# A change to a kernel

A Trainium2 kernel in Tile. Each change is traced through the code before it is run; then its result is given, and at the end why.

## The inputs

From the reference program:

~~~python
kernel_name = 'mk_pixart_resid_d1_seqx_r4_b2ca75'
~~~

The reference program's inputs, by name, type and shape:

~~~text
x: float32 [2, 1024, 256]
cond_1024: float32 [2, 256]
ctx_1024: float32 [2, 77, 256]
L0_xcond_attn1_wq: float32 [256, 1024]
L0_xcond_attn1_wk: float32 [256, 1024]
L0_xcond_attn1_wv: float32 [256, 1024]
L0_xcond_attn1_wo: float32 [1024, 256]
L0_xcond_attn1_bo: float32 [256]
L0_xcond_attn2_wq: float32 [256, 1024]
L0_xcond_attn2_wk: float32 [256, 1024]
L0_xcond_attn2_wv: float32 [256, 1024]
L0_xcond_attn2_wo: float32 [1024, 256]
L0_xcond_attn2_bo: float32 [256]
L0_xcond_ff_w1: float32 [256, 2048]
L0_xcond_ff_b1: float32 [2048]
L0_xcond_ff_w2: float32 [1024, 256]
L0_xcond_ff_b2: float32 [256]
L0_xcond_norm1_w: float32 [256, 512]
L0_xcond_norm1_b: float32 [512]
L0_xcond_norm2_w: float32 [256, 512]
L0_xcond_norm2_b: float32 [512]
L0_xcond_norm3_w: float32 [256, 512]
L0_xcond_norm3_b: float32 [512]
L0_ffn_w1: float32 [1024, 256]
L0_ffn_b1: float32 [1024]
L0_ffn_w2: float32 [256, 1024]
L0_ffn_b2: float32 [256]
~~~

## The kernel

This version passes the check below. Parts that the changes do not touch are left out, as marked.

~~~python
from contextlib import ExitStack
import concourse.bass as bass
import concourse.tile as tile
from concourse import mybir
from concourse.masks import make_identity
from concourse._compat import with_exitstack
FP = mybir.dt.float32
BF = mybir.dt.bfloat16
AF = mybir.ActivationFunctionType
ALU = mybir.AluOpType
AX = mybir.AxisListType
ET = mybir.EngineType
P = 128
B, S, D = 2, 1024, 256
CTX = 77
H, DH = 16, 64
NP = H // 2
INNER = H * DH
DFF = 4 * D
F = 1024
NT = B * S // P
TB = S // P
DC = D // P
EPS = 1e-5
QSCALE = 1.0 / DH ** 0.5
MAGIC = 12582912.0
@with_exitstack
def block_kernel(ctx: ExitStack, tc: tile.TileContext, a: dict, out: bass.AP):
    nc = tc.nc
    PSUM = bass.MemoryType.PSUM
    def g(name):
        return a["L0_" + name]
    ps2 = ctx.enter_context(tc.tile_pool(name="ps2", bufs=2, space=PSUM))
    small_banks = ExitStack()
    def small_pools():
        nonlocal small_banks
        small_banks = ctx.enter_context(ExitStack())
        return [
            small_banks.enter_context(tc.tile_pool(name=n, bufs=2, space=PSUM))
            for n in ("pst", "psa")
        ]
    pst, psa = small_pools()
    def two_banks(name):
        return ps2.tile([P, 1024], FP, tag="s", name=name)
    def bank_t(shape=(P, 512), dt=FP, name="t"):
        return pst.tile(list(shape), dt, tag="t", name=name)
# ... lines 47 to 137 stand in the diff
    def stats(src, blocks):
        n = len(blocks)
        st = small.tile([P, n, 6], FP, tag="st", name="st")
        mv = small.tile([P, n, 2], FP, tag="mv", name="mv")
        rstd = small.tile([P, n], FP, tag="rstd", name="rstd")
        for i, t in enumerate(blocks):
            nc.vector.bn_stats(st[:, i, :], src[:, t, :])
            nc.vector.bn_aggr(mv[:, i, :], st[:, i, :])
        nc.vector.tensor_scalar_add(rstd, mv[:, :, 1], EPS)
        rsqrt(rstd, rstd)
        return mv, rstd
    def normed(dst, src, mv, rstd, i):
        nc.vector.tensor_scalar(
            dst, src, mv[:, i, 0:1], rstd[:, i : i + 1], ALU.subtract, ALU.mult
        )
    def adaln(n, b, xnpool):
        blocks = list(range(b * TB, (b + 1) * TB))
        mv, rstd = stats(r_sb, blocks)
        hT = hpool.tile([P, DC, S], FP, tag="hT", name=f"h{n}T_{b}")
        for half in range(2):
            xn = xnpool.tile([P, 4, D], FP, tag="xn", name=f"xn_{n}_{b}_{half}")
            for i in range(4):
                k = 4 * half + i
                normed(xn[:, i, :], r_sb[:, blocks[k], :], mv, rstd, k)
            for c in range(DC):
                pt = bank_t(name="pt_ln")
                for i in range(4):
                    nc.tensor.transpose(
                        pt[:, i * P : (i + 1) * P], xn[:, i, c * P : (c + 1) * P], ident
                    )
                nc.scalar.activation(
                    hT[:, c, half * 512 : (half + 1) * 512],
                    pt,
                    AF.Identity,
                    bias=scsh[:, n, 1, c, b : b + 1],
                    scale=scsh[:, n, 0, c, b : b + 1],
                )
        return hT
# ... lines 176 to 213 stand in the diff
                )
            o = held[at][:, half * 512 : (half + 1) * 512]
            if which == "q":
                nc.scalar.mul(o, pp, QSCALE)
            else:
                nc.scalar.copy(o, pp)
        def values(b, grp, t):
            if t == 0:
                vs[b, grp] = p2.tile([P, TB, 2 * P], FP, tag="v", name="v")
            pp = piece_bank("pv1")
            for i in range(2):
                for c in range(DC):
# ... lines 226 to 232 stand in the diff
            nc.scalar.copy(
                vs[b, grp][:, t : t + 2, :], pp.rearrange("p (t d) -> p t d", d=256)
            )
        def back_to_tokens(b, grp, t):
            aT = aTs[b, grp]
            po = piece_bank("po")
            for i in range(2):
                for pp in range(2):
# ... lines 241 to 247 stand in the diff
            rv = r_sb[:, b * TB + t : b * TB + t + 2, :]
            nc.vector.tensor_tensor(rv, po.rearrange("p (t d) -> p t d", d=D), rv, ALU.add)
        def place(u):
            return u // (2 * NP), u // 2 % NP, u % 2
        def scores(u, kb):
            b, pair, qh = place(u)
            sc = two_banks("sc")
            for j in range(2):
                rows = slice(j * DH, (j + 1) * DH)
                nc.tensor.matmul(
                    sc[:, j * 512 : (j + 1) * 512],
                    lhsT=kTs[b, pair][rows, kb * P : (kb + 1) * P],
                    rhs=qTs[b, pair][rows, qh * 512 : (qh + 1) * 512],
                    start=True,
                    stop=True,
                )
            sT[u, kb] = p3.tile([P, 1024], FP, tag="sT", name="sT")
            return sc
        def running_max(u, kb, sc):
            if kb == 1:
                maccs[u] = p2.tile([P, 1024], FP, tag="macc", name="macc")
            if kb:
                old = sT[u, 0] if kb == 1 else maccs[u]
                nc.vector.tensor_tensor(maccs[u], old, sc, ALU.max)
        def max_transposed(u):
            mt = two_banks("mt")
            for i in range(8):
                at = slice(i * P, (i + 1) * P)
                nc.tensor.transpose(mt[:, at], maccs[u][:, at], ident)
            mcols[u] = small.tile([P, 8], FP, tag="mcol", name="mcol")
            nc.vector.tensor_reduce(
                mcols[u], mt.rearrange("q (n k) -> q n k", k=P), AX.X, ALU.max
            )
            del maccs[u]
        def max_everywhere(u):
            mbs[u] = psx.tile([P, 1024], FP, tag="mb", name="mb")
            for i in range(8):
                nc.tensor.transpose(
                    mbs[u][:, i * P : (i + 1) * P],
                    mcols[u][:, i : i + 1].to_broadcast([P, P]),
                    ident,
                )
        def shifted(u, kb):
            nc.vector.tensor_tensor(sT[u, kb], sT[u, kb], mbs[u], ALU.subtract)
# ... lines 292 to 297 stand in the diff
                old = sT[u, 0] if kb == 1 else paccs[u]
                nc.gpsimd.tensor_tensor(paccs[u], old, t, ALU.add)
        def times_v(u, kb):
            b, pair, qh = place(u)
            if kb == 0:
                pavs[u] = psx.tile([P, 512], FP, tag="av", name="pav")
            for j in range(2):
                at = pair % 2 * P + j * DH
                nc.tensor.matmul(
                    pavs[u][j * DH : (j + 1) * DH, :],
                    lhsT=vs[b, pair // 2][:, kb, at : at + DH],
                    rhs=sT[u, kb][:, j * 512 : (j + 1) * 512],
                    start=(kb == 0),
                    stop=(kb == TB - 1),
                )
            del sT[u, kb]
        def home(u):
            b, pair, qh = place(u)
            return aTs[b, pair // 2][:, pair % 2, qh * 512 : (qh + 1) * 512]
        def evacuated(u):
            b, pair, qh = place(u)
# ... lines 319 to 355 stand in the diff
                nc.scalar.copy(sT[v, kb], sc)
            v = slot // SLOTS - 1 if q else slot // SLOTS - 2
            old = [(v, 2 * ((q - 1) % SLOTS) + i) for i in range(2)] if 0 <= v < NU else []
            for at in old:
                shifted(*at)
                exponential(*at)
            for v, kb, sc in new:
                running_max(v, kb, sc)
# ... lines 364 to 384 stand in the diff
    wq2 = load_in("xcond_attn2_wq")
    wo2 = load_out("xcond_attn2_wo")
    ffw1 = []
    for c in range(DC):
        t = wring2.tile([P, 2 * DFF], FP, tag="w", name=f"ffw1_{c}")
        nc.sync.dma_start(out=t, in_=g("xcond_ff_w1")[c * P : (c + 1) * P, :])
        ffw1.append(t)
    ffw2 = wring2.tile([P, DFF // P, D], FP, tag="w", name="ffw2")
    nc.sync.dma_start(out=ffw2, in_=g("xcond_ff_w2").rearrange("(c p) n -> p c n", p=P))
    w1raw = wring.tile([P, F // P, D], FP, tag="w", name="w1raw")
    nc.sync.dma_start(out=w1raw, in_=g("ffn_w1").rearrange("(c p) d -> p c d", p=P))
    w2raw = wring.tile([P, DC, F], FP, tag="w", name="w2raw")
    nc.sync.dma_start(out=w2raw, in_=g("ffn_w2").rearrange("(c p) f -> p c f", p=P))
    h2T = []
    with tc.tile_pool(name="cross1", bufs=1) as c1, tc.tile_pool(name="cross2", bufs=2) as c2:
        cT = c1.tile([P, DC, B, CTX], FP, name="cT")
        for b in range(B):
            pt = bank_t(name="pt_c")
            for c in range(DC):
                nc.tensor.transpose(
                    pt[:, c * P : c * P + CTX], ctx_sb[:, b, c * P : (c + 1) * P], ident[:CTX, :CTX]
                )
            nc.vector.tensor_copy(
                cT[:, :, b, :], pt[:, : DC * P].rearrange("p (c k) -> p c k", k=P)[:, :, :CTX]
            )
        k2T = c1.tile([P, NP, B, CTX], FP, name="k2T")
        for pair in range(NP):
            pp = bank_a("pk2")
            for c in range(DC):
                nc.tensor.matmul(
                    pp[:, : B * CTX],
                    lhsT=wk2[:, c, pair * P : (pair + 1) * P],
                    rhs=cT[:, c, :, :].rearrange("p b k -> p (b k)"),
                    start=(c == 0),
                    stop=(c == DC - 1),
                )
            nc.vector.tensor_copy(
                k2T[:, pair, :, :].rearrange("p b k -> p (b k)"), pp[:, : B * CTX]
            )
        v2 = c1.tile([CTX, B, INNER], FP, name="v2")
        for b in range(B):
            for half in range(2):
                pp = bank_a("pv2")
                for c in range(DC):
                    nc.tensor.matmul(
                        pp[:CTX, :],
                        lhsT=cT[:, c, b, :],
                        rhs=wv2[:, c, half * 512 : (half + 1) * 512],
                        start=(c == 0),
                        stop=(c == DC - 1),
                    )
                nc.vector.tensor_copy(v2[:, b, half * 512 : (half + 1) * 512], pp[:CTX, :])
        for b in range(B):
            h2T.append(adaln(1, b, xnpool))
            add_row(r_sb, b, bo2)
        def cross_softmax(q2T, b, j, q0):
            rows = slice(j * DH, (j + 1) * DH)
            sc = two_banks("sc2")
            for pair in range(NP):
                nc.tensor.matmul(
                    sc[:, pair * P : pair * P + CTX],
                    lhsT=q2T[rows, pair, q0 : q0 + P],
                    rhs=k2T[rows, pair, b, :],
                    start=True,
                    stop=True,
                )
            sv = sc.rearrange("p (h k) -> p h k", k=P)[:, :, :CTX]
            m = small.tile([P, NP], FP, tag="m8", name="m8", bufs=3)
            nc.vector.tensor_reduce(m, sv, AX.X, ALU.max)
            pr = c2.tile([P, NP, CTX], FP, tag="pr2", name="pr2", bufs=3)
            nc.vector.tensor_tensor(
                pr, sv, m.unsqueeze(2).to_broadcast([P, NP, CTX]), ALU.subtract
            )
            nc.scalar.activation(pr, pr, AF.Exp)
            tot = small.tile([P, NP], FP, tag="t8", name="t8", bufs=3)
            nc.vector.tensor_reduce(tot, pr, AX.X, ALU.add)
            nc.vector.reciprocal(tot, tot)
            nc.gpsimd.tensor_tensor(
                pr, pr, tot.unsqueeze(2).to_broadcast([P, NP, CTX]), ALU.mult
            )
            return pr
        def cross_transposed(pr, pT, col):
            for half in range(2):
                pt = bank_t(name="pt_p2")
                for i in range(4):
                    nc.tensor.transpose(
                        pt[:CTX, i * P : (i + 1) * P], pr[:, 4 * half + i, :], ident
                    )
                nc.scalar.copy(
                    pT[:, 4 * half : 4 * half + 4, col : col + P],
                    pt[:CTX, :].rearrange("p (k q) -> p k q", q=P),
                )
        def cross_out(b, qh, pTs, aT):
            for pair in range(NP):
                pav = bank_a("pav2")
                for j in range(2):
                    at = pair * P + j * DH
                    nc.tensor.matmul(
                        pav[j * DH : (j + 1) * DH, :],
                        lhsT=v2[:, b, at : at + DH],
                        rhs=pTs[j][:, pair, :],
# ... lines 486 to 488 left out
                nc.vector.tensor_copy(aT[:, pair, :], pav)
            for t in range(0, 4, 2):
                po = bank_a("po2")
                for i in range(2):
                    for pair in range(NP):
                        nc.tensor.matmul(
                            po[:, i * D : (i + 1) * D],
                            lhsT=aT[:, pair, (t + i) * P : (t + i + 1) * P],
                            rhs=wo2[:, pair, :],
                            start=(pair == 0),
                            stop=(pair == NP - 1),
                        )
                at = b * TB + qh * 4 + t
                rv = r_sb[:, at : at + 2, :]
                nc.vector.tensor_tensor(
                    rv, po.rearrange("p (t d) -> p t d", d=D), rv, ALU.add
                )
        late = []
        for b in range(B):
            for qh in range(2):
                q2T = c1.tile([P, NP, 512], FP, tag="q2T", name="q2T")
                for pair in range(NP):
                    pp = bank_a("pq2")
                    for c in range(DC):
                        nc.tensor.matmul(
                            pp,
                            lhsT=wq2[:, c, pair * P : (pair + 1) * P],
                            rhs=h2T[b][:, c, qh * 512 : (qh + 1) * 512],
                            start=(c == 0),
                            stop=(c == DC - 1),
                        )
                    if pair % 2:
                        nc.scalar.mul(q2T[:, pair, :], pp, QSCALE)
                    else:
                        nc.vector.tensor_scalar_mul(q2T[:, pair, :], pp, QSCALE)
                aT = c1.tile([P, NP, 512], FP, tag="aT2", name="aT2")
                pTs = [
                    c2.tile([CTX, NP, 512], FP, tag="pT2", name=f"pT2_{j}") for j in range(2)
                ]
                for qb in range(4):
                    for j in range(2):
# ... lines 530 to 534 left out
                        late.append(step)
                        if len(late) > 2:
                            late.pop(0)()
# ... lines 538 to 540 left out
    for b in range(B):
        h3T.append(adaln(2, b, xnpool))
        add_row(r_sb, b, ffb2)
    w1T = fpool.tile([P, DC, F], BF, name="w1T")
    w2T = fpool.tile([P, F // P, D], BF, name="w2T")
    with tc.tile_pool(name="glu", bufs=2) as gp:
        def ternary(raw, name):
            flat = raw.rearrange("p c n -> p (c n)")
            part = small.tile([P, 1], FP, tag="wpart", name="wpart")
            nc.vector.tensor_reduce(part, flat, AX.X, ALU.add, apply_absolute_value=True)
            pm = bank_a("pm")
            nc.tensor.matmul(pm[:, 0:1], lhsT=ones, rhs=part, start=True, stop=True)
            sw = fpool.tile([P, 1], FP, name="sw_" + name)
            nc.vector.tensor_scalar(sw, pm[:, 0:1], 1.0 / (F * D), 1e-5, ALU.mult, ALU.max)
            inv = small.tile([P, 1], FP, tag="winv", name="winv")
            nc.vector.reciprocal(inv, sw)
            nc.vector.tensor_scalar(flat, flat, inv, 1.0, ALU.mult, ALU.min)
            nc.vector.tensor_scalar(flat, flat, -1.0, MAGIC, ALU.max, ALU.add)
            wq = gp.tile([P, F * D // P], BF, tag="wq", name="wq_" + name)
            nc.vector.tensor_scalar(wq, flat, MAGIC, None, ALU.subtract)
            return wq, sw
        wq, sw1 = ternary(w1raw, "w1")
        for c in range(DC):
            pt = bank_t((P, F // P, P), BF, "pt_w1")
            for f in range(F // P):
                at = f * D + c * P
                nc.tensor.transpose(pt[:, f, :], wq[:, at : at + P], ident_bf)
            nc.vector.tensor_copy(w1T[:, c, :], pt.rearrange("p f q -> p (f q)"))
        wq, sw2 = ternary(w2raw, "w2")
        for half in range(2):
            pt = bank_t((P, 4, D), BF, "pt_w2")
            for i in range(4):
                for c in range(DC):
                    at = c * F + (4 * half + i) * P
                    nc.tensor.transpose(pt[:, i, c * P : (c + 1) * P], wq[:, at : at + P], ident_bf)
            nc.vector.tensor_copy(w2T[:, 4 * half : 4 * half + 4, :], pt)
        def glu_out(t0, gT):
            for t in range(0, 4, 2):
                po = bank_a("po3")
                for i in range(2):
                    for f in range(DFF // P):
                        nc.tensor.matmul(
                            po[:, i * D : (i + 1) * D],
# ... lines 584 to 588 left out
                rv = r_sb[:, t0 + t : t0 + t + 2, :]
                xw = gp.tile([P, 2, D], FP, tag="xw", name="xw")
                nc.sync.dma_start(out=xw, in_=xv[:, t0 + t : t0 + t + 2, :])
                nc.vector.tensor_tensor(
                    rv, po.rearrange("p (t d) -> p t d", d=D), rv, ALU.add
                )
                nc.gpsimd.tensor_tensor(rv, xw, rv, ALU.add)
        last = None
        for b in range(B):
            for half in range(2):
                gT = gp.tile([P, DFF // P, 512], FP, tag="gT", name="gT")
                for f in range(DFF // P):
                    pu = two_banks("pu")
                    for k in range(2):
                        for c in range(DC):
                            at = k * DFF + f * P
                            nc.tensor.matmul(
                                pu[:, k * 512 : (k + 1) * 512],
                                lhsT=ffw1[c][:, at : at + P],
                                rhs=h3T[b][:, c, half * 512 : (half + 1) * 512],
                                start=(c == 0),
                                stop=(c == DC - 1),
                            )
                    ge = gp.tile([P, 512], FP, tag="ge", name="ge", bufs=3)
                    nc.scalar.activation(
                        ge, pu[:, 512:], AF.Gelu, bias=vecT[:, 20 + f : 21 + f]
                    )
                    nc.vector.scalar_tensor_tensor(
                        gT[:, f, :], pu[:, :512], vecT[:, 12 + f : 13 + f], ge, ALU.add, ALU.mult
# ... lines 618 to 620 left out
                last = (b * TB + half * 4, gT)
        glu_out(*last)
    mid_stack.close()
    x_sb = r_sb
    with tc.tile_pool(name="q1", bufs=1) as q1, tc.tile_pool(name="q2", bufs=2) as q2:
        def scales(ssq, am, width, sw, name):
            rms = q1.tile([P, NT], FP, name="rms_" + name)
            qs = q1.tile([P, NT], FP, name="qs_" + name)
            inv = q1.tile([P, NT], FP, name="inv_" + name)
            nc.vector.tensor_scalar(rms, ssq, 1.0 / width, EPS, ALU.mult, ALU.add)
            rsqrt(rms, rms)
            nc.vector.tensor_tensor(am, am, rms, ALU.mult)
            nc.vector.tensor_scalar_max(am, am, 1e-5)
            nc.vector.reciprocal(qs, am)
            nc.vector.tensor_scalar_mul(qs, qs, 127.0)
            nc.vector.tensor_scalar(inv, am, 1.0 / 127.0, sw, ALU.mult, ALU.mult)
            return rms, qs, inv
        def quantised_T(src, n, t, rms, qs):
            tmp = q2.tile([P, n * P], FP, tag=f"tmp{n}", name="tmp")
            nc.vector.tensor_scalar(
                tmp, src, rms[:, t : t + 1], qs[:, t : t + 1], ALU.mult, ALU.mult
# ... lines 642 to 644 left out
            nc.vector.tensor_scalar(
                qi.rearrange("p n q -> p (n q)"), tmp, MAGIC, MAGIC, ALU.add, ALU.subtract
            )
            pt = bank_t((P, n, P), BF, "pt_q")
            for i in range(n):
                nc.tensor.transpose(pt[:, i, :], qi[:, i, :], ident_bf)
            qT = q2.tile([P, n, P], BF, tag=f"qT{n}", name="qT")
            nc.scalar.copy(qT, pt)
            return qT
        ssq1 = q1.tile([P, NT], FP, name="ssq1")
        am1 = q1.tile([P, NT], FP, name="am1")
        ssq2 = q1.tile([P, NT], FP, name="ssq2")
        am2 = q1.tile([P, NT], FP, name="am2")
        hg = q1.tile([P, NT, F], FP, name="hg")
        def measure(src, width, ssq, am, t):
            sq = q1.tile([P, F], BF, tag="sq", name="sq")
            nc.scalar.activation(sq[:, :width], src, AF.Square, accum_out=ssq[:, t : t + 1])
            nc.vector.tensor_reduce(
                am[:, t : t + 1], src, AX.X, ALU.max, apply_absolute_value=True
            )
        z = q1.tile([P, NT, D], FP, name="z")
        mv, rstd = stats(x_sb, list(range(NT)))
        for t in range(NT):
            normed(z[:, t, :], x_sb[:, t, :], mv, rstd, t)
            measure(z[:, t, :], D, ssq1, am1, t)
        for b in range(B):
            add_row(x_sb, b, qb2)
        rms, qs, inv = scales(ssq1, am1, D, sw1, "1")
        nextT = quantised_T(z[:, 0, :], DC, 0, rms, qs)
        for t in range(NT):
            zT = nextT
            if t + 1 < NT:
                nextT = quantised_T(z[:, t + 1, :], DC, t + 1, rms, qs)
            pu = two_banks("pu1")
            for half in range(2):
                for c in range(DC):
                    nc.tensor.matmul(
                        pu[:, half * 512 : (half + 1) * 512],
                        lhsT=zT[:, c, :],
                        rhs=w1T[:, c, half * 512 : (half + 1) * 512],
                        start=(c == 0),
                        stop=(c == DC - 1),
                    )
            hv = hg[:, t, :]
            nc.vector.scalar_tensor_tensor(
                hv, pu, inv[:, t : t + 1], qb1, ALU.mult, ALU.add
            )
            nc.scalar.activation(hv, hv, AF.Gelu)
            measure(hv, F, ssq2, am2, t)
        rms, qs, inv = scales(ssq2, am2, F, sw2, "2")
        ov = out.rearrange("b (t p) d -> p (b t) d", p=P)
        nextT = quantised_T(hg[:, 0, :], F // P, 0, rms, qs)
        for t in range(NT):
            hqT = nextT
            if t + 1 < NT:
                nextT = quantised_T(hg[:, t + 1, :], F // P, t + 1, rms, qs)
            po = bank_a("po4")
            for f in range(F // P):
                nc.tensor.matmul(
                    po[:, :D],
# ... lines 705 to 707 left out
                    stop=(f == F // P - 1),
                )
            nc.vector.scalar_tensor_tensor(
                x_sb[:, t, :], po[:, :D], inv[:, t : t + 1], x_sb[:, t, :], ALU.mult, ALU.add
# ... lines 712 to 718 left out
_INS = (["x", "cond_1024", "ctx_1024"] + ["L0_xcond_" + n for n in _X]
        + ["L0_ffn_w1", "L0_ffn_b1", "L0_ffn_w2", "L0_ffn_b2"])
def kernel(**inputs):
# ... lines 722 to 734 left out
    o = nc.dram_tensor("out_0_dram", (B, S, D), FP, kind="ExternalOutput").ap()
# ... lines 736 to 739 left out
~~~

## The check

Each version is built for the chip and then run in the instruction-level simulator with its race detector on. The run must end, and the outputs must be finite and agree with the reference within bounds. A version can fail by a data race, a semaphore race, a deadlock, NaN or inf, wrong values, a read of memory that it has not written, or a refusal by the build. The simulator fills memory that was never written with NaN and refuses most reads of bytes that still belong to an earlier tile. Tile gives a tile its slot at its first write; tiles of one tag take their slots in the order in which the code first writes them, while other ready work may be reordered; a deadlock over slots is found when the kernel is built.

## Change 1, to the kernel above

~~~diff
--- before.py
+++ after.py
@@ -47,91 +47,22 @@
     def bank_a(name="acc"):
         return psa.tile([P, 512], FP, tag="a", name=name)
     const = ctx.enter_context(tc.tile_pool(name="const", bufs=1))
-    wring = ctx.enter_context(tc.tile_pool(name="wring", bufs=4))
     small = ctx.enter_context(tc.tile_pool(name="small", bufs=2))
     hpool = ctx.enter_context(tc.tile_pool(name="hT", bufs=2))
     r_sb = const.tile([P, NT, D], FP, name="r_sb")
     xv = a["x"].rearrange("b (t p) d -> p (b t) d", p=P)
-    x_stack = ExitStack()
-    xpool = x_stack.enter_context(tc.tile_pool(name="x0", bufs=1))
-    xnpool = x_stack.enter_context(tc.tile_pool(name="xn0", bufs=2))
-    x_in = xpool.tile([P, NT, D], FP, name="x_in")
-    for i in range(0, NT, 4):
-        nc.sync.dma_start(out=x_in[:, i : i + 4, :], in_=xv[:, i : i + 4, :])
-    NV = 32
-    start_stack = ExitStack()
     ident = const.tile([P, P], FP, name="ident")
     make_identity(nc, ident)
     ident_bf = const.tile([P, P], BF, name="ident_bf")
-    nc.vector.tensor_copy(ident_bf, ident)
     ones = const.tile([P, P], FP, name="ones")
     nc.gpsimd.memset(ones, 1.0)
+    NV = 32
     vecT = const.tile([P, NV], FP, name="vecT")
     scsh = const.tile([P, 3, 2, DC, B], FP, name="scsh")
-    start = start_stack.enter_context(tc.tile_pool(name="start", bufs=1))
-    vec = start.tile([NV, P], FP, name="vec")
-    for n in range(3):
-        nc.sync.dma_start(
-            out=vec[4 * n : 4 * n + 4, :],
-            in_=g(f"xcond_norm{n + 1}_b").rearrange("(o p) -> o p", p=P),
-        )
-    nc.sync.dma_start(out=vec[12:28, :], in_=g("xcond_ff_b1").rearrange("(o p) -> o p", p=P))
-    for c in range(DC):
-        nc.sync.dma_start(
-            out=vec[28 + B * c : 28 + B * (c + 1), :], in_=a["cond_1024"][:, c * P : (c + 1) * P]
-        )
-    nw = start.tile([P, 3, DC, 2 * D], FP, name="nw")
-    for n in range(3):
-        nc.sync.dma_start(
-            out=nw[:, n, :, :], in_=g(f"xcond_norm{n + 1}_w").rearrange("(c p) f -> p c f", p=P)
-        )
-    def load_in(name):
-        t = wring.tile([P, DC, INNER], FP, tag="w", name="w_" + name)
-        nc.sync.dma_start(out=t, in_=g(name).rearrange("(c p) n -> p c n", p=P))
-        return t
-    def load_out(name):
-        t = wring.tile([P, NP, D], FP, tag="w", name="w_" + name)
-        nc.sync.dma_start(out=t, in_=g(name).rearrange("(c p) n -> p c n", p=P))
-        return t
-    wv1 = load_in("xcond_attn1_wv")
-    wq1 = load_in("xcond_attn1_wq")
-    wk1 = load_in("xcond_attn1_wk")
-    wo1 = load_out("xcond_attn1_wo")
     def load_row(name, n):
         t = const.tile([P, n], FP, name="row_" + name)
         nc.sync.dma_start(out=t, in_=g(name).partition_broadcast(P))
         return t
-    bo1 = load_row("xcond_attn1_bo", D)
-    bo2 = load_row("xcond_attn2_bo", D)
-    ffb2 = load_row("xcond_ff_b2", D)
-    qb1 = load_row("ffn_b1", F)
-    qb2 = load_row("ffn_b2", D)
-    ctx_sb = const.tile([CTX, B, D], FP, name="ctx_sb")
-    nc.sync.dma_start(out=ctx_sb, in_=a["ctx_1024"].rearrange("b k d -> k b d"))
-    pv = bank_t(name="pv")
-    nc.tensor.transpose(pv[:, :NV], vec, ident[:NV, :NV])
-    nc.vector.tensor_copy(vecT, pv[:, :NV])
-    pe = bank_a("pe")
-    for n in range(3):
-        for oc in range(4):
-            at = (n * 4 + oc) * B
-            for c in range(DC):
-                nc.tensor.matmul(
-                    pe[:, at : at + B],
-                    lhsT=nw[:, n, c, oc * P : (oc + 1) * P],
-                    rhs=vecT[:, 28 + B * c : 28 + B * (c + 1)],
-                    start=(c == 0),
-                    stop=(c == DC - 1),
-                )
-    nc.vector.tensor_tensor(
-        scsh.rearrange("p n s c b -> p (n s c) b"),
-        pe[:, : 12 * B].rearrange("p (o b) -> p o b", b=B),
-        vecT[:, 0:12].unsqueeze(2).to_broadcast([P, 12, B]),
-        ALU.add,
-    )
-    for n in range(3):
-        nc.vector.tensor_scalar_add(scsh[:, n, 0, :, :], scsh[:, n, 0, :, :], 1.0)
-    start_stack.close()
     def rsqrt(dst, src):
         nc.scalar.sqrt(dst, src)
         nc.vector.reciprocal(dst, dst)
@@ -176,38 +107,99 @@
     def add_row(dst, b, row):
         v = dst[:, b * TB : (b + 1) * TB, :]
         nc.gpsimd.tensor_tensor(v, v, row.unsqueeze(1).to_broadcast([P, TB, D]), ALU.add)
-    h1T = []
-    for b in range(B):
-        blocks = list(range(b * TB, (b + 1) * TB))
-        mv, rstd = stats(x_in, blocks)
-        for i, t in enumerate(blocks):
-            normed(r_sb[:, t, :], x_in[:, t, :], mv, rstd, i)
-        h1T.append(adaln(0, b, xnpool))
-        add_row(r_sb, b, bo1)
-    x_stack.close()
     NU = B * NP * 2
     SLOTS = TB // 2
     LAG = 6
     small_banks.close()
-    with tc.tile_pool(name="self1", bufs=1) as p1, tc.tile_pool(
-        name="self2", bufs=2
-    ) as p2, tc.tile_pool(name="self3", bufs=14) as p3, tc.tile_pool(
-        name="psx", bufs=1, space=PSUM
-    ) as psx, tc.manual_schedule(engines={ET.PE, ET.DVE, ET.Activation, ET.Pool}):
+    with ExitStack() as sa:
+        p1 = sa.enter_context(tc.tile_pool(name="self1", bufs=1))
+        p2 = sa.enter_context(tc.tile_pool(name="self2", bufs=2))
+        p3 = sa.enter_context(tc.tile_pool(name="self3", bufs=14))
+        xnp = sa.enter_context(tc.tile_pool(name="xn1", bufs=2))
+        psx = sa.enter_context(tc.tile_pool(name="psx", bufs=1, space=PSUM))
+        sa.enter_context(
+            tc.manual_schedule(engines={ET.PE, ET.DVE, ET.Activation, ET.Pool})
+        )
         qTs, kTs, vs, aTs, pavs, mcols, mbs = {}, {}, {}, {}, {}, {}, {}
-        sT, maccs, paccs = {}, {}, {}
+        sT, maccs, paccs, rinvs, tots = {}, {}, {}, {}, {}
+        wqs, wks, wvs, wos = {}, {}, {}, {}
+        def load_pair(n):
+            at = n % NP * P
+            for held, w in ((wks, "wk"), (wqs, "wq")):
+                held[n] = p2.tile([P, DC, P], FP, tag=w, name=w)
+                nc.sync.dma_start(
+                    out=held[n],
+                    in_=g("xcond_attn1_" + w).rearrange("(c p) n -> p c n", p=P)[
+                        :, :, at : at + P
+                    ],
+                )
+        def load_wv(n):
+            at = n % (NP // 2) * 256
+            wvs[n] = p2.tile([P, DC, 256], FP, tag="wv", name="wv")
+            nc.sync.dma_start(
+                out=wvs[n],
+                in_=g("xcond_attn1_wv").rearrange("(c p) n -> p c n", p=P)[:, :, at : at + 256],
+            )
+        def load_wo(n):
+            at = n % (NP // 2) * 2
+            wos[n] = p2.tile([P, 2, D], FP, tag="wo", name="wo")
+            nc.sync.dma_start(
+                out=wos[n],
+                in_=g("xcond_attn1_wo").rearrange("(c p) n -> p c n", p=P)[:, at : at + 2, :],
+            )
+        vec = p1.tile([NV, P], FP, name="vec")
+        nw = p1.tile([P, 3, DC, 2 * D], FP, name="nw")
+        for n in range(3):
+            nc.scalar.dma_start(
+                out=vec[4 * n : 4 * n + 4, :],
+                in_=g(f"xcond_norm{n + 1}_b").rearrange("(o p) -> o p", p=P),
+            )
+        for c in range(DC):
+            nc.scalar.dma_start(
+                out=vec[28 + B * c : 28 + B * (c + 1), :],
+                in_=a["cond_1024"][:, c * P : (c + 1) * P],
+            )
+        nc.scalar.dma_start(
+            out=vec[12:28, :], in_=g("xcond_ff_b1").rearrange("(o p) -> o p", p=P)
+        )
+        def load_x(t, n):
+            nc.sync.dma_start(out=r_sb[:, t : t + n, :], in_=xv[:, t : t + n, :])
+        def load_nw(n):
+            nc.sync.dma_start(
+                out=nw[:, n, :, :], in_=g(f"xcond_norm{n + 1}_w").rearrange("(c p) f -> p c f", p=P)
+            )
+        load_x(0, 2)
+        load_x(2, 2)
+        load_nw(0)
+        load_x(4, 4)
+        load_pair(0)
+        load_wv(0)
+        load_x(8, 4)
+        load_x(12, 4)
+        load_pair(1)
+        bo1 = load_row("xcond_attn1_bo", D)
+        load_nw(1)
+        load_nw(2)
+        load_wo(0)
+        bo2 = load_row("xcond_attn2_bo", D)
+        ffb2 = load_row("xcond_ff_b2", D)
+        qb1 = load_row("ffn_b1", F)
+        qb2 = load_row("ffn_b2", D)
+        ctx_sb = const.tile([CTX, B, D], FP, name="ctx_sb")
+        nc.sync.dma_start(out=ctx_sb, in_=a["ctx_1024"].rearrange("b k d -> k b d"))
         def piece_bank(name):
             return psx.tile([P, 512], FP, tag="f", name=name)
         def project(b, pair, which, half):
-            held, w = (qTs, wq1) if which == "q" else (kTs, wk1)
+            held, w = (qTs, wqs) if which == "q" else (kTs, wks)
             at = (b, pair)
+            w = w[b * NP + pair]
             if half == 0:
                 held[at] = p2.tile([P, S], FP, tag=which + "T", name=which + "T")
             pp = piece_bank("pp")
             for c in range(DC):
                 nc.tensor.matmul(
                     pp,
-                    lhsT=w[:, c, pair * P : (pair + 1) * P],
+                    lhsT=w[:, c, :],
                     rhs=h1T[b][:, c, half * 512 : (half + 1) * 512],
                     start=(c == 0),
                     stop=(c == DC - 1),
@@ -226,7 +218,7 @@
                     nc.tensor.matmul(
                         pp[:, i * 256 : (i + 1) * 256],
                         lhsT=h1T[b][:, c, (t + i) * P : (t + i + 1) * P],
-                        rhs=wv1[:, c, grp * 256 : (grp + 1) * 256],
+                        rhs=wvs[b * NP // 2 + grp][:, c, :],
                         start=(c == 0),
                         stop=(c == DC - 1),
                     )
@@ -241,7 +233,7 @@
                     nc.tensor.matmul(
                         po[:, i * D : (i + 1) * D],
                         lhsT=aT[:, pp, (t + i) * P : (t + i + 1) * P],
-                        rhs=wo1[:, 2 * grp + pp, :],
+                        rhs=wos[b * NP // 2 + grp][:, pp, :],
                         start=(pp == 0),
                         stop=(pp == 1),
                     )
@@ -292,6 +284,8 @@
         def exponential(u, kb):
             t = sT[u, kb]
             nc.scalar.activation(t, t, AF.Exp)
+            if u == NU - 1:
+                return
             if kb == 1:
                 paccs[u] = p2.tile([P, 1024], FP, tag="pacc", name="pacc")
             if kb:
@@ -319,37 +313,139 @@
             if pair % 2 == 0 and qh == 0:
                 aTs[b, pair // 2] = p2.tile([P, 2, S], FP, tag="aT", name="aT")
             nc.scalar.copy(home(u), pavs.pop(u))
-        def normalised(u):
-            tot = two_banks("tot")
+        def sums_by_ones(tot, src, start, stop):
             for j in range(2):
                 nc.tensor.matmul(
                     tot[j * DH : (j + 1) * DH, :512],
                     lhsT=ones[:, :DH],
-                    rhs=paccs[u][:, j * 512 : (j + 1) * 512],
-                    start=True,
-                    stop=True,
-                )
-            rinv = p1.tile([P, 512], FP, tag="rinv", name="rinv")
-            nc.vector.reciprocal(rinv, tot[:, :512])
-            nc.gpsimd.tensor_tensor(home(u), home(u), rinv, ALU.mult)
-            del paccs[u]
-        pieces = {}
-        for n in range(B * NP // 2):
+                    rhs=src[:, j * 512 : (j + 1) * 512],
+                    start=start,
+                    stop=stop,
+                )
+        def summed(u):
+            if u in paccs:
+                tots[u] = two_banks("tot")
+                sums_by_ones(tots[u], paccs.pop(u), True, True)
+            rinvs[u] = p1.tile([P, 512], FP, tag="rinv", name="rinv")
+            nc.scalar.copy(rinvs[u], tots.pop(u)[:, :512])
+        def inverted(u, part):
+            at = slice(part * P, (part + 1) * P)
+            nc.vector.reciprocal(rinvs[u][:, at], rinvs[u][:, at])
+        def normalised(u):
+            nc.gpsimd.tensor_tensor(home(u), home(u), rinvs.pop(u), ALU.mult)
+        h1T, mvs, rws, xns = {}, {}, {}, {}
+        def first_stats(b, half):
+            st = small.tile([P, 4, 6], FP, tag="st4", name="st")
+            mv = mvs[b, half] = small.tile([P, 4, 2], FP, tag="mv4", name="mv", bufs=4)
+            rw = rws[b, half] = small.tile([P, 3, 4], FP, tag="rw4", name="rw", bufs=4)
+            for i in range(4):
+                nc.vector.bn_stats(st[:, i, :], r_sb[:, b * TB + 4 * half + i, :])
+                nc.vector.bn_aggr(mv[:, i, :], st[:, i, :])
+            nc.vector.tensor_scalar(rw[:, 0, :], mv[:, :, 1], 1.0 + EPS, EPS * EPS, ALU.mult, ALU.add)
+            nc.vector.tensor_scalar_add(rw[:, 1, :], mv[:, :, 1], EPS)
+            rsqrt(rw[:, :2, :], rw[:, :2, :])
+        def first_xn(b, half, on_act):
+            xn = xns[b, half] = xnp.tile([P, 4, D], FP, tag="xn", name="xn")
+            mv, rw = mvs[b, half], rws[b, half]
+            if on_act:
+                nc.vector.scalar_tensor_tensor(
+                    rw[:, 2, :], mv[:, :, 0], -1.0, rw[:, 0, :], ALU.mult, ALU.mult
+                )
+            for i in range(4):
+                src = r_sb[:, b * TB + 4 * half + i, :]
+                if on_act:
+                    nc.scalar.activation(
+                        xn[:, i, :], src, AF.Identity,
+                        bias=rw[:, 2, i : i + 1], scale=rw[:, 0, i : i + 1],
+                    )
+                else:
+                    normed(xn[:, i, :], src, mv, rw[:, 0, :], i)
+        def first_T(b, half, c):
+            if b not in h1T:
+                h1T[b] = hpool.tile([P, DC, S], FP, tag="hT", name=f"h1T_{b}")
+            pt = psx.tile([P, 512], FP, tag="av", name="pt_ln")
+            for i in range(4):
+                nc.tensor.transpose(
+                    pt[:, i * P : (i + 1) * P], xns[b, half][:, i, c * P : (c + 1) * P], ident
+                )
+            nc.scalar.activation(
+                h1T[b][:, c, half * 512 : (half + 1) * 512],
+                pt,
+                AF.Identity,
+                bias=scsh[:, 0, 1, c, b : b + 1],
+                scale=scsh[:, 0, 0, c, b : b + 1],
+            )
+        def first_y(b, half):
+            for i in range(4):
+                v = r_sb[:, b * TB + 4 * half + i, :]
+                nc.gpsimd.tensor_scalar(
+                    v, v, mvs[b, half][:, i, 0:1], rws[b, half][:, 1, i : i + 1],
+                    ALU.subtract, ALU.mult,
+                )
+        def shift_scale(n):
+            pe = psx.tile([P, 512], FP, tag="av", name="pe")
+            for oc in range(4):
+                for c in range(DC):
+                    nc.tensor.matmul(
+                        pe[:, oc * B : (oc + 1) * B],
+                        lhsT=nw[:, n, c, oc * P : (oc + 1) * P],
+                        rhs=vecT[:, 28 + B * c : 28 + B * (c + 1)],
+                        start=(c == 0),
+                        stop=(c == DC - 1),
+                    )
+            nc.vector.tensor_tensor(
+                scsh[:, n, :, :, :].rearrange("p s c b -> p (s c) b"),
+                pe[:, : 4 * B].rearrange("p (o b) -> p o b", b=B),
+                vecT[:, 4 * n : 4 * n + 4].unsqueeze(2).to_broadcast([P, 4, B]),
+                ALU.add,
+            )
+            nc.vector.tensor_scalar_add(scsh[:, n, 0, :, :], scsh[:, n, 0, :, :], 1.0)
+        pieces, extras = {}, {}
+        NG = B * NP // 2
+        for n in range(NG):
             b, grp = n // (NP // 2), n % (NP // 2)
             at = 4 * SLOTS * n
             for k in range(4):
                 which, half = "kq"[k // 2], k % 2
                 pieces[at + k if n else at + 4 + k] = (project, b, 2 * grp + 1, which, half)
-                pieces[at + 4 * SLOTS + 7 + k] = (back_to_tokens, b, grp, 2 * k)
+                pieces[at + 25 + k if n < NG - 1 else at + (20, 21, 23, 24)[k]] = (
+                    back_to_tokens, b, grp, 2 * k
+                )
                 if n:
-                    pieces[at - 5 + k] = (project, b, 2 * grp, which, half)
-                pieces[at + (0, 4, 5, 6)[k] - 1 + (k > 0) if n else at + k] = (
-                    values, b, grp, 2 * k
-                )
-        for k in range(4):
-            project(0, 0, "kq"[k // 2], k % 2)
+                    pieces[at + (-9, -8, -3, -2)[k]] = (project, b, 2 * grp, which, half)
+                pieces[at + (-1, 4, 5, 6)[k] if n else at + k] = (values, b, grp, 2 * k)
+            if n + 1 < NG:
+                extras.setdefault(at + 1, []).append((load_pair, 2 * n + 2))
+                extras.setdefault(at + 2, []).append((load_wv, n + 1))
+                extras.setdefault(at + 8, []).append((load_pair, 2 * n + 3))
+                extras.setdefault(at + 12, []).append((load_wo, n + 1))
+        extras[0] = [(first_stats, 1, 0), (project, 0, 0, "k", 1)]
+        extras[1].insert(0, (project, 0, 0, "q", 1))
+        extras[1] += [(first_stats, 1, 1), (first_xn, 1, 0, False)]
+        extras[2] += [(first_y, 1, 0), (first_T, 1, 0, 0), (first_T, 1, 0, 1)]
+        extras[3] = [(first_xn, 1, 1, False), (first_y, 1, 1), (first_T, 1, 1, 0),
+                     (first_T, 1, 1, 1), (add_row, r_sb, 1, bo1)]
+        extras[4] = [(shift_scale, 1)]
+        extras[5] = [(shift_scale, 2)]
+        pv = psx.tile([P, 512], FP, tag="f", name="pv")
+        nc.tensor.transpose(pv[:, :NV], vec, ident[:NV, :NV])
+        nc.vector.tensor_copy(vecT, pv[:, :NV])
+        first_stats(0, 0)
+        first_xn(0, 0, True)
+        first_y(0, 0)
+        first_stats(0, 1)
+        shift_scale(0)
+        first_T(0, 0, 0)
+        first_T(0, 0, 1)
+        first_xn(0, 1, False)
+        first_y(0, 1)
+        project(0, 0, "k", 0)
+        first_T(0, 1, 0)
+        project(0, 0, "q", 0)
+        first_T(0, 1, 1)
+        add_row(r_sb, 0, bo1)
         NS = NU * SLOTS
-        for slot in range(NS + 4 * SLOTS):
+        for slot in range(NS + 12):
             u, q = slot // SLOTS, slot % SLOTS
             new = [(u, 2 * q + i, scores(u, 2 * q + i)) for i in range(2)] if slot < NS else []
             for v, kb, sc in new:
@@ -364,21 +460,54 @@
             w, k = (slot - LAG) // SLOTS, (slot - LAG) % SLOTS
             if 0 <= w < NU:
                 for i in range(2):
+                    if w == NU - 1:
+                        if not k and not i:
+                            tots[w] = two_banks("tot")
+                        sums_by_ones(tots[w], sT[w, 2 * k + i], k + i == 0, k == SLOTS - 1 and i == 1)
                     times_v(w, 2 * k + i)
                 if k == SLOTS - 1:
                     evacuated(w)
             if q == 0 and 0 <= u - 1 < NU:
                 max_transposed(u - 1)
-            if q == 2 and 0 <= u - 2 < NU:
-                normalised(u - 2)
+            if slot == NS + 5:
+                summed(NU - 1)
+                for part in range(4):
+                    inverted(NU - 1, part)
+                normalised(NU - 1)
+            elif q == 2 and 0 <= u - 2 < NU - 1:
+                summed(u - 2)
+                inverted(u - 2, 0)
+            elif q == 3 and 0 <= u - 2 < NU - 1:
+                inverted(u - 2, 1)
+                if u - 2 == NU - 2:
+                    for part in range(2, 4):
+                        inverted(u - 2, part)
+                    normalised(u - 2)
+            elif q == 0 and 0 <= u - 3 < NU - 2:
+                inverted(u - 3, 2)
+                inverted(u - 3, 3)
+                normalised(u - 3)
+            for job in extras.pop(slot, []):
+                job[0](*job[1:])
             if slot in pieces:
                 pieces[slot][0](*pieces[slot][1:])
             if q == 0 and 0 <= u - 1 < NU:
                 max_everywhere(u - 1)
+        assert not extras and max(pieces) < NS + 12
     pst, psa = small_pools()
     fpool = ctx.enter_context(tc.tile_pool(name="ffn", bufs=1))
     mid_stack = ExitStack()
     xnpool = mid_stack.enter_context(tc.tile_pool(name="xn", bufs=2))
+    wring = mid_stack.enter_context(tc.tile_pool(name="wring", bufs=4))
+    nc.vector.tensor_copy(ident_bf, ident)
+    def load_in(name):
+        t = wring.tile([P, DC, INNER], FP, tag="w", name="w_" + name)
+        nc.sync.dma_start(out=t, in_=g(name).rearrange("(c p) n -> p c n", p=P))
+        return t
+    def load_out(name):
+        t = wring.tile([P, NP, D], FP, tag="w", name="w_" + name)
+        nc.sync.dma_start(out=t, in_=g(name).rearrange("(c p) n -> p c n", p=P))
+        return t
     wring2 = mid_stack.enter_context(tc.tile_pool(name="wring2", bufs=3))
     wk2 = load_in("xcond_attn2_wk")
     wv2 = load_in("xcond_attn2_wv")
~~~

### Trace

1. The diff, hunk by hunk.
 - Hunk 1 drops the `x0`, `xn0` and `start` pools, the early loads and the early `wring`. `ident_bf` is only declared.
 - Hunk 2 drops the `h1T` prologue. It opens `self1/2/3`, `xn1` and `psx` under `manual_schedule`, adds weight tiles per pair (tags `wk`, `wq`) and per group (tags `wv`, `wo`), two slots each, loads `x` into `r_sb`, and makes `project` use `wks`/`wqs`.
 - Hunks 3 and 4 move `values` and `back_to_tokens` to `wvs` and `wos`, keyed by `b * NP // 2 + grp`.
 - Hunk 5 makes `exponential` skip `paccs` for the last unit.
 - Hunk 6 splits normalisation into `summed`/`inverted`/`normalised`, adds the `first_*` helpers and `shift_scale`, and re-plans `pieces` and `extras`.
 - Hunk 7 changes the loop tail, `tots[NU - 1]`, and re-creates `wring` and `ident_bf` later.

2. PSUM. `ps2` holds 2 x 2 banks. `psx` holds `f` 1, `av` 1 and `mb` 2 banks. That is 8 of 8, since `small_banks.close()` precedes it. New `av` users are `pt_ln` (prologue, slots 2 and 3) and `pe` (prologue, slots 4 and 5). The first `pavs` comes at slot LAG = 6. All are in code order with readers right after, so no overlap arises.

3. SBUF per partition. `self3` 56 KiB. `self2`: q/k 16, v 16, aT 16, macc/pacc 16, weights 12, making 76. `self1` about 14.5, `xn1` 8, `hT` 16, const about 28, small about 2. The sum is near 200 KiB against about 208 usable, so it fits.

4. First norm algebra. Is one pass equal to two? Row 0 is 1/sqrt(v(1+EPS)+EPS²). Two norms give 1/sqrt(v+EPS) times 1/sqrt(v/(v+EPS)+EPS), the same value. `first_y` uses row 1, 1/sqrt(v+EPS), which is the old `r_sb`. `first_xn` reads `r_sb` before `first_y` overwrites it, for each (b, half), and `add_row` follows both halves. The algebra and order hold.

5. Vector params. `vec` rows 0..11 come from the norm biases, 12..27 from `ff_b1`, and 28..31 from cond. All 32 are written before the transpose into `vecT`. `shift_scale(n)` reads `nw[:, n]`, loaded by `load_nw(n)`, and `vecT[:, 4n:4n+4]`. `scsh[:, 0]` is ready before `first_T(0, 0, 0)`. Norms 1 and 2 are filled at slots 4 and 5 and read only after the loop.

6. Weight ring. For n, `load_pair(2n+2)` at 16n+1 replaces pair 2n, whose last projection is at 16n-2, or for n = 0 the `project(0,0,"q",1)` inserted ahead of it. `load_pair(2n+3)` at 16n+8 comes after slot 16n+3 (n = 0: 7). `load_wv(n+1)` at 16n+2 replaces group n-1, last read at 16n-10 (n = 1: 3). These close.

7. `wo`: `load_wo(2)` sits in `extras[28]`, while `back_to_tokens(0, 0, 6)` is `pieces[28]`, and extras run first. Is this a slot cycle? The release of wo 0 depends on all its accessors, including that matmul. The matmul does not depend on wo 2, and the DMA is on sync, which is outside the manual engines. The DMA simply goes later. wo 2 is first read at slot 57. No cycle.

8. Last unit. NU = 32, NS = 128. `tots[31]` is taken at slot 130 ahead of `tot` for unit 30: two `s` slots, with no scores then and `mt` for 31 already at 128. `sums_by_ones` runs at k = 0..3 over slots 130..133. `exponential` has produced kb 0,1 at 129 and kb 6,7 at 132. The two j halves are in different quadrants, so their starts do not clear each other. At slot 133 `summed(31)` follows the stop.

9. `rinv` has one slot. `summed(u)` is at 4u+10 and `normalised(u)` at 4u+12, before the next at 4u+14. Unit 30 finishes at 131. `home(u)` is evacuated at 4u+9. `back_to_tokens` for group n starts at 16n+25, after the last normalise at 16n+24. The last group's slots 132, 133 need units 28 and 30 (done 131), and 135, 136 need 31 (done 133). Fine.

10. `pieces` keys. Is each slot used once? For n >= 1, modulo 16:
 - projections of the odd pair: 0..3
 - values: 4, 5, 6 and 15
 - even pair of the next group: 7, 8, 13, 14
 - back_to_tokens: 9..12 (the last group: slots 132, 133, 135, 136)

 All are distinct there. For n = 0, values take 0..3 and the odd pair takes `at + 4 + k`, that is 4, 5, 6, 7. Then n = 1 writes `pieces[at + (-9, -8, -3, -2)[k]]` with at = 16, giving 7, 8, 13, 14. Key 7 is assigned twice.

11. What is lost? For n = 0, k = 3: `"kq"[1]` is q and half = 1, so `pieces[7] = (project, 0, 1, "q", 1)`. At n = 1, k = 0 it becomes `(project, 0, 2, "k", 0)`. The dictionary keeps the second. Does anything else project (0, 1, "q", 1)? The extras at slots 0 and 1 and the prologue calls cover pair 0 only. The assert tests `extras` and `max(pieces)`, not collisions. The removed offset `at - 5 + k` gave 11..14 and had no clash.

12. Consequence. `qTs[0, 1]` is created at slot 6 by half 0, and only columns 0..511 are written. Unit 3 is `place(3)` = (0, 1, 1), at slots 12..15. `scores(3, kb)` reads `qTs[0, 1][rows, 512:1024]`. Nothing writes those bytes in this tile.

13. What do the bytes hold? `qT` has two slots. Pair 0 took the first and pair 1 is the first tenant of the second. The pools that used to run ahead (`x0`, `start`) are gone, and `self2` is live beside const, small and `hT`, so no earlier tile is seen there. The bytes are the simulator's NaN fill. The build has a valid half-0 writer for the tile, so nothing shown makes it refuse. The matmul of slot 12 puts NaN in `sc`, and it moves on through `sT`, the max, the exponential and `home(3)` into `r_sb`.

14. Weighing. The ring, bank and tail changes close, and the late `wo` load only waits. The lost projection is certain on every schedule and is met at slot 12. It is a read of unwritten bytes in cause. Since the fill is NaN and no former tile owns the bytes, the expected report is NaN on the way, with a refusal for an unwritten read as the nearest alternative.

Verdict before the run: it produces NaN or inf (chance of passing: 3 in 100).

### Result

The version read memory that it had not written, or went out of bounds.

~~~text
RuntimeError: Attempt to read data for sbuf tensor qT_507 (id: 69) accessed memory that's uninitialized
~~~

## Trying a fix

Steps 10 to 12 found this fault: `qT_507` is likely the tile of `qTs[0, 1]`, whose columns 512 to 1023 lost their writer at key 7. Moving pair 2's two K halves to free slots 8 and 9 restores it; only n = 1 collides.

~~~diff
--- before.py
+++ after.py
@@ -413,5 +413,6 @@
                 )
                 if n:
-                    pieces[at + (-9, -8, -3, -2)[k]] = (project, b, 2 * grp, which, half)
+                    early = (-9, -8, -3, -2) if n > 1 else (-8, -7, -3, -2)
+                    pieces[at + early[k]] = (project, b, 2 * grp, which, half)
                 pieces[at + (-1, 4, 5, 6)[k] if n else at + k] = (values, b, grp, 2 * k)
             if n + 1 < NG:
~~~

Key 7 keeps `(project, 0, 1, "q", 1)`, five slots before unit 3 reads it. Pair 2's projections take 8, 9, 13 and 14, all free for n = 1 and before its first scores at slot 16. Its weights arrive from slot 1 and are replaced only from slot 17. No space is added. Later groups keep distinct keys. The remaining risk is a second fault in the late `wo` load, the bank order or the last unit's tail. Chance of passing: 88 in 100.

The patched version passed the check.

The run confirms that key 7 was the fault: with pair 1's query projection kept, the check passes (the patched version was not run on a chip). The patch cures it and adds no wait. It gives up only the planned slots 7 and 8 for pair 2's key halves at n = 1, which move to 8 and 9. Moving pair 1's last query half to a free slot from 9 to 11 is another place to try, not run here: it would then stand after `load_pair(3)` of slot 8 in the code, so the load that replaces pair 1's query weights would have to wait for it.

## Why change 1 failed

The deciding rule is that a read of bytes no instruction wrote can fail the check, as the check's own text states, and for this matmul it did. Before the change the offset `at - 5 + k` placed the even pair at 11 to 14 for n = 1, clear of the odd pair's 4 to 7. A chip would be harmed too (not run): by the code, half of one pair's queries are never computed, so attention would use leftover bytes.

The trace in hindsight. The trace had the cause right and the outcome wrong: it expected NaN, and the simulator refused the read itself. Steps 10 to 12 decided the cause, and their key 7, slot 6 and slot 12 recount correctly.

Step 13 is false at "The matmul of slot 12 puts NaN in `sc`" and in the path of the NaN that it gives from there, since the message shows that the access was stopped. Its "nothing shown makes it refuse" speaks of the build, and the message is of a read in the run; what the step left out is that the check lists a read of unwritten memory as a failure of its own. Step 14's "the expected report is NaN on the way" falls with it; the nearest alternative it named is what happened.

The patched version leaves the bank use, weight rings, late `wo` load and tail of steps 2 to 9 unchanged, and its pass found no fault in them in the simulator.

To carry over. When jobs are planned in a dictionary keyed by slot, list the keys of the first groups, where the offsets differ from the steady state, and check that no assignment overwrites another. If a job is lost, find the first read of what it should have written: in this check a matmul's read of bytes with no writer, as here in `scores`, is refused at the read, before any NaN can spread.
